# A change to a kernel

A Trainium2 kernel in Tile. Each change is traced through the code before it is run; then its result is given, and at the end why.

## The inputs

From the reference program:

~~~python
kernel_name = 'mk_seq_postln_d1_jaxref_r4_fa05a4'
~~~

The reference program's inputs, by name, type and shape:

~~~text
L0_attn_x: float32 [8, 1024, 256]
L0_attn_Wq: float32 [256, 256]
L0_attn_bq: float32 [256]
L0_attn_Wk: float32 [256, 256]
L0_attn_bk: float32 [256]
L0_attn_Wv: float32 [256, 256]
L0_attn_bv: float32 [256]
L0_attn_Wo: float32 [256, 256]
L0_attn_bo: float32 [256]
L0_ffn_router_w0: float32 [256, 32]
L0_ffn_wg0: float32 [32, 256, 128]
L0_ffn_wu0: float32 [32, 256, 128]
L0_ffn_wd0: float32 [32, 128, 256]
L0_ffn_router_w1: float32 [256, 32]
L0_ffn_wg1: float32 [32, 256, 128]
L0_ffn_wu1: float32 [32, 256, 128]
L0_ffn_wd1: float32 [32, 128, 256]
~~~

## The kernel

This version passes the check below. Parts that the changes do not touch are left out, as marked.

~~~python
from collections import defaultdict
from contextlib import ExitStack, nullcontext
import numpy as np
import concourse.bass as bass
import concourse.tile as tile
from concourse import mybir
from concourse.bass import ds, ts
from concourse.masks import make_identity
from concourse._compat import with_exitstack
F32 = mybir.dt.float32
BF16 = mybir.dt.bfloat16
I32 = mybir.dt.int32
U32 = mybir.dt.uint32
AF = mybir.ActivationFunctionType
ALU = mybir.AluOpType
AX = mybir.AxisListType
P = 128
B, L, D = 8, 1024, 256
H, DH = 16, 16
E, HID, TOPK = 32, 128, 2
NG = H // 4
NTB = L // P
NT = B * NTB
NU = B * NG
CAP = B * L
BLK = 256
NBLK = B * L * TOPK // BLK + E
EPS = 1e-5
SPU = 2 * NTB
SPB = NG * SPU
LEAD = 8
KQ = 96
QPARTS = (0, 1, 2, 0, 1, 0)
KPARTS = (0, 0, 0, 1, 1, 2)
def bc(ap, axis, n):
    ap = ap.unsqueeze(axis)
    shape = list(ap.shape)
    shape[axis] = n
    return ap.to_broadcast(shape)
@with_exitstack
def postln_attn_moe_kernel(ctx: ExitStack, tc: tile.TileContext, x, Wq, bq, Wk, bk, Wv, bv, Wo, bo,
                           rw0, wg0, wu0, wd0, rw1, wg1, wu1, wd1, rope, out):
    nc = tc.nc
    PSUM = bass.MemoryType.PSUM
    const = ctx.enter_context(tc.tile_pool(name="const", bufs=1))
    dram = ctx.enter_context(tc.tile_pool(name="dram", bufs=1, space=bass.MemoryType.DRAM))
    xs = [dram.tile([E * CAP, D], F32, name=f"xs{g}") for g in range(2)]
    ys = [dram.tile([NBLK * BLK, D], F32, name=f"ys{g}") for g in range(2)]
    yd = dram.tile([B * L, D], F32, name="yd")
# ... lines 50 to 56 stand in the diff
        return tc.keep_in_program_order(nc.sync.dma_start(dst, src))
    ident = const.tile([P, P], F32, name="ident")
    make_identity(nc, ident)
    identb = const.tile([P, P], BF16, name="identb")
    nc.vector.tensor_copy(identb, ident)
    ones = const.tile([P, P], F32, name="ones")
    nc.vector.memset(ones, 1.0)
    before = const.tile([P, P], F32, name="before")
    nc.gpsimd.memset(before, 1.0)
    nc.gpsimd.affine_select(out=before, in_=before, compare_op=ALU.is_gt, fill=0.0, base=0,
                            pattern=[[1, P]], channel_multiplier=-1)
    epsc = const.tile([P, 1], F32, name="epsc")
    nc.vector.memset(epsc, EPS)
    iota_e = const.tile([P, E], F32, name="iota_e")
    nc.gpsimd.iota(iota_e, pattern=[[1, E]], base=0, channel_multiplier=0,
                   allow_small_or_imprecise_dtypes=True)
    iota_r = const.tile([P, E], F32, name="iota_r")
    nc.gpsimd.iota(iota_r, pattern=[[BLK, E]], base=0, channel_multiplier=0,
                   allow_small_or_imprecise_dtypes=True)
    iota_p = const.tile([P, 1], F32, name="iota_p")
    nc.gpsimd.iota(iota_p, pattern=[[1, 1]], base=0, channel_multiplier=1,
                   allow_small_or_imprecise_dtypes=True)
    idx_all = const.tile([P, 2, B, 2 * NTB], F32, name="idx_all")
    rank_all = const.tile([P, 2, B, 2 * NTB], F32, name="rank_all")
    wt_all = const.tile([P, 2, B, 2 * NTB], F32, name="wt_all")
    pos_all = const.tile([P, 2, B, 2 * NTB], I32, name="pos_all")
    count = const.tile([P, 2 * E], F32, name="count")
    nc.vector.memset(count, 0.0)
    attn = ExitStack()
    wpool = attn.enter_context(tc.tile_pool(name="wpool", bufs=1))
    cs = wpool.tile([P, 2, L], F32, name="cs")
    wqT = wpool.tile([P, 2, 2, P], F32, name="wqT")
    wkT = wpool.tile([P, 2, 2, P], F32, name="wkT")
    wvT = wpool.tile([P, 2, D], F32, name="wvT")
    woT = wpool.tile([P, 2, D], F32, name="woT")
    wr = wpool.tile([P, 2, 2 * E], F32, name="wr")
    bqc = wpool.tile([P, 2], F32, name="bqc")
    bkc = wpool.tile([P, 2], F32, name="bkc")
    bob = wpool.tile([P, D], F32, name="bob")
    vt = [wpool.tile([P, NTB, H, DH + 1], F32, name=f"vt{i}") for i in range(2)]
    qs = [wpool.tile([KQ + 3, 4, L], BF16, name=f"qs{i}") for i in range(3)]
    ks = [wpool.tile([KQ + 3, 4, L], BF16, name=f"ks{i}") for i in range(3)]
# ... lines 99 to 105 stand in the diff
        return w8.tile([P, 2, L], F32, tag="w8", name=name)
    xin = {}
# ... lines 108 to 132 stand in the diff
                    nc.tensor.transpose(ps[:, ic, ts(oc, P)], wn[name][:, oc, ts(ic, P)], ident)
            for ic in range(2):
                if name in "qk":
                    for a in range(2):
                        nc.vector.tensor_copy(
                            dst[:, ic, a, :].rearrange("p (h i) -> p h i", h=H),
                            ps[:, ic, 0:D].rearrange("p (h a i) -> p h a i", a=2, i=DH // 2)[:, :, a, :])
                else:
                    nc.vector.tensor_copy(dst[:, ic, :], ps[:, ic, 0:D])
        bvr = wl.tile([P, 2, P], F32, name="bvr")
        for c in range(2):
            nc.vector.tensor_scalar_mul(bvr[:, c, :], ones, bvc[:, c : c + 1])
        ps = ps2("psbo")
        for c in range(2):
            nc.tensor.matmul(ps[:, 0, 0:D], bvr[:, c, :], woT[:, c, :], start=(c == 0), stop=(c == 1))
        nc.vector.tensor_tensor(bob, bo1, ps[:, 0, 0:D], ALU.add)
    for i in range(3):
        nc.gpsimd.memset(ks[i][KQ : KQ + 3, :, :], 1.0)
    for v in vt:
        nc.gpsimd.memset(v[:, :, :, DH:], 1.0)
    zero = wpool.tile([P, D], F32, name="zero")
    nc.gpsimd.memset(zero, 0.0)
# ... lines 155 to 160 stand in the diff
            xT[b] = wide(f"xT{b}")
        ps = ps2(f"psx{b}_{half}")
        for t in range(4):
            for ic in range(2):
                nc.tensor.transpose(ps[:, ic, ts(t, P)], xin[b][:, half * 4 + t, ts(ic, P)], ident)
        nc.scalar.copy(xT[b][:, :, ts(half, 512)], ps)
    def project_qk(b, op, half):
        if half == 0:
            raw[b, op] = wide(f"raw{b}_{op}")
        ps = ps2(f"psqk{b}_{op}_{half}")
        w, bias = ((wqT, bqc), (wkT, bkc))[op]
        for a in range(2):
            for ic in range(2):
                nc.tensor.matmul(ps[:, a, :], w[:, ic, a, :], xT[b][:, ic, ts(half, 512)],
                                 start=(ic == 0), stop=(ic == 1))
        for a in range(2):
            nc.scalar.activation(raw[b, op][:, a, ts(half, 512)], ps[:, a, :], AF.Identity,
                                 bias=bias[:, a : a + 1])
    def rotate(b, op, eng):
        r = raw.pop((b, op))
        t = wide(f"rt{b}_{op}")
        cos, sin = cs[:, 0, :], cs[:, 1, :]
        for a in range(2):
            eng.tensor_tensor(t[:, a, :], r[:, a, :], sin, ALU.mult)
        for a in range(2):
# ... lines 186 to 207 stand in the diff
        for t in range(4):
            for ic in range(2):
                nc.tensor.matmul(v4[:, t, :], xT[b][:, ic, ts(half * 4 + t, P)], wvT[:, ic, :],
                                 start=(ic == 0), stop=(ic == 1))
        nc.scalar.copy(vt[b % 2][:, ts(half, 4), :, 0:DH], v4.rearrange("p t (h i) -> p t h i", h=H))
    negm = {}
    def max_tile(m):
        u, k = divmod(m, 4 * NTB)
        t, j = divmod(k, 4)
        if k == 0:
            negm[u] = a2.tile([P, NTB, 4], F32, tag="negm", name=f"negm{u}")
        ps = ps2(f"psm{u}_{k}")
        for half in range(2):
            nc.tensor.matmul(ps[:, half, :], qs[u % 3][0:KQ, j, ts(t, P)],
                             ks[u % 3][0:KQ, j, ts(half, 512)], start=True, stop=True)
        nc.vector.tensor_reduce(negm[u][:, t, j : j + 1], ps.rearrange("p a n -> p (a n)"), AX.X,
                                ALU.max, negate=True)
    negp = {}
    def max_split(u):
        n = negm.pop(u)
        negp[u] = pt = a2.tile([P, NTB, 3, 4], BF16, tag="negp", name=f"negp{u}")
        nc.vector.tensor_copy(pt[:, :, 0, :], n)
        nc.vector.tensor_tensor(n, n, pt[:, :, 0, :], ALU.subtract)
        nc.vector.tensor_copy(pt[:, :, 1, :], n)
        nc.vector.tensor_tensor(pt[:, :, 2, :], n, pt[:, :, 1, :], ALU.subtract)
    def max_turn(u):
        pt = negp.pop(u)
        ps = p2.tile([P, L], BF16, tag="p2", name=f"psn{u}")
        for t in range(NTB):
            nc.tensor.transpose(ps[0:12, ts(t, P)], pt[:, t].rearrange("p s j -> p (s j)"), identb)
        nm = a2.tile([12, L], BF16, tag="nm", name=f"nm{u}")
        nc.scalar.copy(nm, ps[0:12, :])
        load(qs[u % 3][KQ : KQ + 3, :, :], nm)
    es = {}
    def score(u, s, j):
        half, c = divmod(s, NTB)
        if j == 0:
            es[u, s] = a3.tile([P, 4, 512], F32, tag="es", name=f"es{u}_{s}")
        ps = p1.tile([P, 512], F32, tag="p1", name=f"pss{u}_{s}_{j}")
        nc.tensor.matmul(ps, ks[u % 3][:, j, ts(c, P)], qs[u % 3][:, j, ts(half, 512)],
                         start=True, stop=True)
        nc.scalar.activation(es[u, s][:, j, :], ps, AF.Exp, scale=DH ** -0.5)
    def values(u, s):
        half, c = divmod(s, NTB)
        b, g = divmod(u, NG)
        e = es.pop((u, s))
        for j in range(4):
            nc.tensor.matmul(av[ds(32 * j, DH + 1), :], vt[b % 2][:, c, 4 * g + j, :], e[:, j, :],
                             start=(c == 0), stop=(c == NTB - 1))
        if c == NTB - 1:
            ev = a2.tile([P, 512], F32, tag="ev", name=f"ev{u}_{half}")
            nc.scalar.copy(ev, av)
            load(avd[b % 2][ts(g, 4), :, ts(half, 512)], ev)
    def layernorm_stats(pool, rows, n, name):
        st = pool.tile([P, n, 6], F32, tag="bst", name=f"bst{name}")
        mv = pool.tile([P, n, 2], F32, tag="mv", name=f"mv{name}")
        for i in range(n):
            nc.vector.bn_stats(st[:, i, :], rows[:, i, :])
            nc.vector.bn_aggr(mv[:, i, :], st[:, i, :])
# ... lines 267 to 301 stand in the diff
                                     start=(c == 0), stop=(c == 1))
# ... lines 303 to 397 stand in the diff
                    s = 2 * t + k
                    sca = nc.gpsimd.indirect_dma_start(
                        out=xs[g][:, :],
                        out_offset=bass.IndirectOffsetOnAxis(ap=self.spos[:, g, s : s + 1], axis=0),
                        in_=self.rows[:, t, :], in_offset=None)
# ... lines 403 to 430 stand in the diff
    for b in range(1, B):
        s0 = SPB * (b - 1) - 8
        at(s0 - 4, lambda b=b: load_x(b))
        for half in range(2):
            at(s0 + half, lambda b=b, h=half: make_xT(b, h))
            for op in range(2):
                at(s0 + 2 + 4 * op + 2 * half, lambda b=b, o=op, h=half: project_qk(b, o, h))
# ... lines 438 to 471 stand in the diff
        more = m < 4 * NTB * NU
        u, s = divmod(step, SPU)
        live = 0 <= step < NS
        if live:
            score(u, s, 0)
            score(u, s, 1)
        if more:
            max_tile(m)
        if live:
            score(u, s, 2)
            score(u, s, 3)
        if more:
            max_tile(m + 1)
        if step >= 1:
            values(*divmod(step - 1, SPU))
        run(step)
    for step in sorted(todo):
        run(step)
    attn.close()
    dp = ctx.enter_context(tc.tile_pool(name="dp", bufs=1))
    d2 = ctx.enter_context(tc.tile_pool(name="d2", bufs=2))
    nb = dp.tile([P, 2 * E], F32, name="nb")
    big = dp.tile([P, 2 * E, E], F32, name="big")
    nc.vector.tensor_tensor(big, bc(count, 2, E), bc(iota_r, 1, 2 * E), ALU.is_gt)
    nc.vector.tensor_reduce(nb, big, AX.X, ALU.add)
    ends = nb.rearrange("p (g e) -> p g e", g=2)
    step = 1
    while step < E:
        nxt = dp.tile([P, 2, E], F32, name=f"ends{step}")
        nc.vector.tensor_copy(nxt[:, :, 0:step], ends[:, :, 0:step])
        nc.vector.tensor_tensor(nxt[:, :, step:], ends[:, :, step:], ends[:, :, 0 : E - step], ALU.add)
        ends, step = nxt, 2 * step
    first = dp.tile([P, 2, E], F32, name="first")
    nc.vector.tensor_tensor(first, ends, nb.rearrange("p (g e) -> p g e", g=2), ALU.subtract)
    nc.vector.tensor_scalar_mul(first, first, float(BLK))
    cnt = count.rearrange("p (g e) -> p g e", g=2)
    nbv = nb.rearrange("p (g e) -> p g e", g=2)
    lim = dp.tile([P, 2, E], F32, name="lim")
    nc.vector.tensor_scalar(lim, cnt, float(-BLK), 0.0, op0=ALU.add, op1=ALU.max)
    thr = dp.tile([P, 2, E], F32, name="thr")
    nc.vector.tensor_scalar(thr, nbv, -1.0, float(BLK), op0=ALU.add, op1=ALU.mult)
    sh = dp.tile([P, 2, E], F32, name="sh")
    nc.vector.tensor_tensor(sh, thr, lim, ALU.subtract)
    blk = dp.tile([P, 2, 2], I32, name="blk")
    for g in range(2):
        o = dp.tile([P, E], F32, tag="bo", name=f"bo{g}")
        o2 = dp.tile([P, E], F32, tag="bo2", name=f"bo2{g}")
        v = dp.tile([P, 4], F32, tag="bv", name=f"bv{g}")
        nc.vector.tensor_scalar(o, ends[:, g, :], iota_p, None, op0=ALU.is_le)
        nc.vector.tensor_reduce(v[:, 0:1], o, AX.X, ALU.add)
        nc.vector.tensor_scalar_min(v[:, 0:1], v[:, 0:1], float(E - 1))
        nc.vector.tensor_scalar(o, iota_e, v[:, 0:1], None, op0=ALU.is_equal)
        nc.vector.tensor_tensor(o2, o, first[:, g, :], ALU.mult)
        nc.vector.tensor_reduce(v[:, 1:2], o2, AX.X, ALU.add)
        nc.vector.tensor_tensor(o2, o, lim[:, g, :], ALU.mult)
        nc.vector.tensor_reduce(v[:, 2:3], o2, AX.X, ALU.add)
        nc.vector.scalar_tensor_tensor(v[:, 1:2], iota_p, float(BLK), v[:, 1:2], op0=ALU.mult,
                                       op1=ALU.subtract)
        nc.vector.tensor_tensor(v[:, 1:2], v[:, 1:2], v[:, 2:3], ALU.min)
        nc.vector.scalar_tensor_tensor(v[:, 3:4], v[:, 0:1], float(CAP), v[:, 1:2], op0=ALU.mult,
                                       op1=ALU.add)
        nc.vector.tensor_copy(blk[:, g, 0:1], v[:, 0:1])
        nc.vector.tensor_copy(blk[:, g, 1:2], v[:, 3:4])
    yres = dp.tile([P, NT, D], F32, name="yres")
    for b in range(B):
        nc.scalar.dma_start(yres[:, ts(b, NTB), :], ydv[:, ts(b, NTB), :])
    for g in range(2):
        for b in range(0, B, 2):
            ix = idx_all[:, g, b : b + 2, :].rearrange("p b s -> p (b s)")
            rk = rank_all[:, g, b : b + 2, :].rearrange("p b s -> p (b s)")
            n = 4 * NTB
            oh = d2.tile([P, n, E], F32, tag="oh2", name=f"oh2{g}_{b}")
            nc.vector.tensor_tensor(oh, bc(ix, 2, E), bc(iota_e, 1, n), ALU.is_equal)
            look = []
            for i, tab in enumerate((first, thr, sh)):
                pr = d2.tile([P, n, E], F32, tag="pr", name=f"pr{g}_{b}_{i}")
                nc.gpsimd.tensor_tensor(pr, oh, bc(tab[:, g, :], 1, n), ALU.mult)
                sl = d2.tile([P, n], F32, tag=f"sl{i}", name=f"sl{g}_{b}_{i}")
                nc.vector.tensor_reduce(sl, pr, AX.X, ALU.add)
                look.append(sl)
            f, t, h = look
            nc.vector.tensor_tensor(t, rk, t, ALU.is_ge)
            nc.vector.tensor_tensor(h, h, t, ALU.mult)
            nc.vector.tensor_tensor(f, f, h, ALU.add)
            nc.vector.tensor_tensor(pos_all[:, g, b : b + 2, :].rearrange("p b s -> p (b s)"), f, rk,
                                    ALU.add)
    def slot(g, i, k):
        b, t = divmod(i, NTB)
        return bass.IndirectOffsetOnAxis(ap=pos_all[:, g, b, 2 * t + k : 2 * t + k + 1], axis=0)
    w3 = ctx.enter_context(tc.tile_pool(name="w3", bufs=4))
    m3 = ctx.enter_context(tc.tile_pool(name="m3", bufs=3))
    g6 = ctx.enter_context(tc.tile_pool(name="g6", bufs=8))
    px = ctx.enter_context(tc.tile_pool(name="px", bufs=2, space=PSUM))
    pg = ctx.enter_context(tc.tile_pool(name="pg", bufs=3, space=PSUM))
    py = ctx.enter_context(tc.tile_pool(name="py", bufs=2, space=PSUM))
    weights = ((wg0, wu0, wd0), (wg1, wu1, wd1))
    xload = []
    def block(g, n):
        nm = f"{g}_{n}"
        with tc.issue_after(xload[-4]) if len(xload) >= 4 else nullcontext():
            e = nc.sync.value_load(blk[n : n + 1, g, 0:1], min_val=0, max_val=E - 1)
            r0 = nc.sync.value_load(blk[n : n + 1, g, 1:2], min_val=0, max_val=E * CAP - BLK)
        wgu = w3.tile([P, 2, 2, HID], F32, tag="wgu", name=f"wgu{nm}")
        wdt = w3.tile([P, D], F32, tag="wd", name=f"wd{nm}")
        for i in range(2):
            nc.sync.dma_start(wgu[:, i, :, :].rearrange("p j f -> p (j f)"),
                              weights[g][i][ds(e, 1)].rearrange("e (p j) f -> p (e j f)", j=2))
        nc.sync.dma_start(wdt, weights[g][2][ds(e, 1)].rearrange("e p f -> p (e f)"))
        xb = m3.tile([P, 2, D], F32, tag="xb", name=f"xb{nm}")
        ld = nc.sync.dma_start(xb, xs[g][ds(r0, BLK), :].rearrange("(s p) d -> p s d", p=P))
        xload.append(ld.ins)
        ps = px.tile([P, 2, BLK], F32, tag="px", name=f"px{nm}")
        for j in range(2):
            for s in range(2):
                nc.tensor.transpose(ps[:, j, ts(s, P)], xb[:, s, j:D:2], ident)
        xbT = m3.tile([P, 2, BLK], F32, tag="xbT", name=f"xbT{nm}")
        nc.vector.tensor_copy(xbT, ps)
        pgu = pg.tile([P, 2, BLK], F32, tag="pgu", name=f"pgu{nm}")
# ... lines 590 to 592 left out
        hT = m3.tile([P, BLK], F32, tag="hT", name=f"hT{nm}")
        nc.scalar.activation(hT, pgu[:, 0, :], AF.Silu)
        nc.vector.tensor_tensor(hT, hT, pgu[:, 1, :], ALU.mult)
        pyt = py.tile([P, 2, D], F32, tag="py", name=f"py{nm}")
        for s in range(2):
            nc.tensor.matmul(pyt[:, s, :], hT[:, ts(s, P)], wdt, start=True, stop=True)
        yb = m3.tile([P, 2, D], F32, tag="yb", name=f"yb{nm}")
        nc.scalar.copy(yb, pyt)
        nc.scalar.dma_start(ys[g][ts(n, BLK), :].rearrange("(s p) d -> p s d", p=P), yb)
    def combine(g, i):
        b, t = divmod(i, NTB)
        for k in range(2):
            y = g6.tile([P, D], F32, tag="y", name=f"y{g}_{i}_{k}")
            nc.gpsimd.indirect_dma_start(out=y, out_offset=None, in_=ys[g][:, :], in_offset=slot(g, i, k))
            nc.vector.scalar_tensor_tensor(yres[:, i, :], y, wt_all[:, g, b, 2 * t + k : 2 * t + k + 1],
                                           yres[:, i, :], op0=ALU.mult, op1=ALU.add)
# ... lines 609 to 617 left out
    for i in range(0, NT, 4):
        for j in range(i, i + 4):
            combine(1, j)
        rows = yres[:, i : i + 4, :]
        mv = layernorm_stats(m3, rows, 4, f"f{i}")
        o = m3.tile([P, 4, D], F32, tag="o", name=f"o{i}")
        for j in range(4):
            nc.vector.tensor_scalar(o[:, j, :], rows[:, j, :], mv[:, j, 0:1], mv[:, j, 1:2],
                                    op0=ALU.subtract, op1=ALU.mult)
        nc.sync.dma_start(ov[:, i : i + 4, :], o)
def rope_table():
    inv = np.float32(1.0) / np.float32(10000.0) ** (np.arange(0, DH, 2, dtype=np.float32) / np.float32(DH))
    freqs = np.outer(inv, np.arange(L, dtype=np.float32))
    rows = np.stack([np.cos(freqs), np.sin(freqs)], axis=1).astype(np.float32)
    return np.ascontiguousarray(np.tile(rows, (H, 1, 1)))
# ... lines 633 to 635 left out
def kernel(**inputs):
# ... lines 637 to 643 left out
    args.append(nc.dram_tensor("out_0_dram", (B, L, D), F32, kind="ExternalOutput").ap())
# ... lines 645 to 648 left out
~~~

## The check

Each version is built for the chip and then run in the instruction-level simulator with its race detector on. The run must end, and the outputs must be finite and agree with the reference within bounds. A version can fail by a data race, a semaphore race, a deadlock, NaN or inf, wrong values, a read of memory that it has not written, or a refusal by the build. The simulator fills memory that was never written with NaN and refuses most reads of bytes that still belong to an earlier tile. Tile gives a tile its slot at its first write; tiles of one tag take their slots in the order in which the code first writes them, while other ready work may be reordered; a deadlock over slots is found when the kernel is built. The race detector takes semaphore waits and drains, with what follows from them, as order. Queue order serves between TensorE's matmuls and transposes, except in the row-tile case below; on another engine it does not order a compute instruction's write after an earlier compute instruction's read, whatever the distance. It also counts as data races, when nothing orders them, two engines on one PSUM bank and 32-partition quadrant, reads included; two matmuls from different row tiles of one tiling mode into one bank and quadrant; and two Pool instructions in which different Q7 cores both read or both write the same 16 partitions, the cores being counted from each operand's start partition. A wait on an engine's compute instruction covers its earlier compute instructions. Most reads of SBUF or PSUM bytes last written under another tensor's name are refused, padding included.

## Change 1, to the kernel above

~~~diff
--- before.py
+++ after.py
@@ -50,7 +50,7 @@
     qd = [dram.tile([H, 6, DH // 2, 2 * L], BF16, name=f"qd{i}") for i in range(2)]
     kd = [dram.tile([H, 6, DH // 2, 2 * L], BF16, name=f"kd{i}") for i in range(2)]
     avd = [dram.tile([H, 32, L], F32, name=f"avd{i}") for i in range(2)]
-    rzd = [dram.tile([P, P], F32, name=f"rzd{i}") for i in range(2)]
+    rzd = [dram.tile([P, 64], F32, name=f"rzd{i}") for i in range(2)]
     xv = x.rearrange("b l d -> (b l) d").rearrange("(t p) d -> p t d", p=P)
     ydv = yd.rearrange("(t p) d -> p t d", p=P)
     def load(dst, src):
@@ -99,7 +99,8 @@
     p2 = attn.enter_context(tc.tile_pool(name="p2", bufs=2, space=PSUM))
     p1 = attn.enter_context(tc.tile_pool(name="p1", bufs=3, space=PSUM))
     pa = attn.enter_context(tc.tile_pool(name="pa", bufs=1, space=PSUM))
-    w8 = attn.enter_context(tc.tile_pool(name="w8", bufs=5))
+    w8 = attn.enter_context(tc.tile_pool(name="w8", bufs=4))
+    w4 = attn.enter_context(tc.tile_pool(name="w4", bufs=3))
     def ps2(name):
         return p2.tile([P, 2, 512], F32, tag="p2", name=name)
     def wide(name):
@@ -108,25 +109,29 @@
     def load_x(b):
         xin[b] = w8.tile([P, NTB, D], F32, tag="w8", name=f"xin{b}")
         load(xin[b], xv[:, ts(b, NTB), :])
-    load_x(0)
     av = pa.tile([P, 512], F32, name="av")
     nc.vector.memset(av, 0.0)
     with tc.tile_pool(name="wload", bufs=1) as wl:
         wn = {}
-        for name, w in (("q", Wq), ("k", Wk), ("v", Wv), ("o", Wo)):
+        for name in "kqvo":
             wn[name] = wl.tile([P, 2, D], F32, name=f"w{name}")
-            nc.scalar.dma_start(wn[name], w.rearrange("(c p) i -> p c i", p=P))
-        for v, dst in ((bq, bqc), (bk, bkc)):
+        w = {"q": Wq, "k": Wk, "v": Wv, "o": Wo}
+        for name in "kq":
+            nc.scalar.dma_start(wn[name], w[name].rearrange("(c p) i -> p c i", p=P))
+        load_x(0)
+        for v, dst in ((bk, bkc), (bq, bqc)):
             for a in range(2):
                 nc.scalar.dma_start(dst[:, a : a + 1], v.rearrange("(h a i) -> a h i", a=2, i=DH // 2)[a])
-        nc.scalar.dma_start(cs, rope)
+        load(cs, rope)
+        for name in "vo":
+            load(wn[name], w[name].rearrange("(c p) i -> p c i", p=P))
         bvc = wl.tile([P, 2], F32, name="bvc")
-        nc.scalar.dma_start(bvc, bv.rearrange("(c p) -> p c", p=P))
+        load(bvc, bv.rearrange("(c p) -> p c", p=P))
         bo1 = wl.tile([P, D], F32, name="bo1")
-        nc.scalar.dma_start(bo1, bo.partition_broadcast(P))
-        for g, w in enumerate((rw0, rw1)):
-            nc.scalar.dma_start(wr[:, :, ts(g, E)], w.rearrange("(c p) e -> p c e", p=P))
-        for name, dst in (("q", wqT), ("k", wkT), ("v", wvT), ("o", woT)):
+        load(bo1, bo.partition_broadcast(P))
+        for g, r in enumerate((rw0, rw1)):
+            load(wr[:, :, ts(g, E)], r.rearrange("(c p) e -> p c e", p=P))
+        for name, dst in (("k", wkT), ("q", wqT), ("v", wvT), ("o", woT)):
             ps = ps2(f"wT{name}")
             for ic in range(2):
                 for oc in range(2):
@@ -155,6 +160,11 @@
     a1 = attn.enter_context(tc.tile_pool(name="a1", bufs=1))
     a2 = attn.enter_context(tc.tile_pool(name="a2", bufs=2))
     a3 = attn.enter_context(tc.tile_pool(name="a3", bufs=3))
+    ptp = attn.enter_context(tc.tile_pool(name="ptp", bufs=4))
+    def zeros(g, q):
+        dst = xs[g].rearrange("(e n) d -> n e d", e=E)
+        for i in range(BLK // P):
+            load(dst[ts(i, P), ts(q, 8), :], bc(zero, 1, 8))
     xT, raw, tmp = {}, {}, {}
     def make_xT(b, half):
         if half == 0:
@@ -186,22 +196,21 @@
             eng.tensor_tensor(r[:, a, :], r[:, a, :], cos, ALU.mult)
         eng.tensor_tensor(r[:, 0, :], r[:, 0, :], t[:, 1, :], ALU.subtract)
         eng.tensor_tensor(r[:, 1, :], r[:, 1, :], t[:, 0, :], ALU.add)
-        pt = a1.tile([P, 3, 2, L], BF16, tag="pt", name=f"pt{b}_{op}")
-        raw[b, op] = pt
-        eng.tensor_copy(pt[:, 0], r)
-        eng.tensor_tensor(r, r, pt[:, 0], ALU.subtract)
-        eng.tensor_copy(pt[:, 1], r)
-        eng.tensor_tensor(pt[:, 2], r, pt[:, 1], ALU.subtract)
-    def store_parts(b, op):
-        pt = raw.pop((b, op))
+        h, m, l = raw[b, op] = [ptp.tile([P, 2, L], BF16, tag="pt", name=f"pt{b}_{op}_{i}") for i in range(3)]
+        eng.tensor_copy(h, r)
+        eng.tensor_tensor(r, r, h, ALU.subtract)
+        eng.tensor_copy(m, r)
+        eng.tensor_tensor(l, r, m, ALU.subtract)
+    def store_parts(b, op, heads):
+        pt = raw[b, op]
         dst, parts = ((qd, QPARTS), (kd, KPARTS))[op]
-        for i, part in enumerate(parts):
-            load(dst[b % 2][:, i], pt[:, part].rearrange("p a t -> p (a t)"))
-    def load_stack(u):
+        rows = ds(heads.start * 8, len(heads) * 8)
+        for i in sorted(range(6), key=lambda i: parts[i]):
+            load(dst[b % 2][heads.start : heads.stop, i], pt[parts[i]][rows].rearrange("p a t -> p (a t)"))
+    def load_stack(u, op):
         b, g = divmod(u, NG)
-        for src, dst in ((qd, qs), (kd, ks)):
-            load(dst[u % 3][0:KQ],
-                              src[b % 2][ts(g, 4)].rearrange("h b i (a t) -> (b i a) h t", a=2))
+        src, dst = ((qd, qs), (kd, ks))[op]
+        load(dst[u % 3][0:KQ], src[b % 2][ts(g, 4)].rearrange("h b i (a t) -> (b i a) h t", a=2))
     def project_v(b, half):
         ps = ps2(f"psv{b}_{half}")
         v4 = ps.rearrange("p a (c d) -> p (a c) d", d=D)
@@ -267,35 +276,37 @@
         nc.scalar.activation(mv[:, :, 1], mv[:, :, 1], AF.Sqrt, bias=epsc)
         nc.vector.reciprocal(mv[:, :, 1], mv[:, :, 1])
         return mv
-    S = 2 * NTB
+    NH = NTB // 2
+    S = 2 * NH
     class Tail:
-        def __init__(self, b):
-            self.b = b
+        def __init__(self, b, half):
+            self.b, self.half = b, half
+            self.nm = f"{b}_{half}"
+            self.tiles = ds(b * NTB + half * NH, NH)
+            self.slots = ts(half, S)
         def load_rows(self):
-            b = self.b
-            self.rows = a2.tile([P, NTB, D], F32, tag="rows", name=f"rows{b}")
-            load(self.rows, xv[:, ts(b, NTB), :])
+            self.rows = a2.tile([P, NH, D], F32, tag="rows", name=f"rows{self.nm}")
+            load(self.rows, xv[:, self.tiles, :])
         def add_bo(self):
-            nc.gpsimd.tensor_tensor(self.rows, self.rows, bc(bob, 1, NTB), ALU.add)
+            nc.gpsimd.tensor_tensor(self.rows, self.rows, bc(bob, 1, NH), ALU.add)
         def sums(self):
-            b = self.b
-            self.z = a1.tile([P, P], F32, tag="z", name=f"z{b}")
-            load(self.z, avd[b % 2][:, DH, :].rearrange("h (t n) -> h t n", n=P))
-            self.at = wide(f"at{b}")
+            src = avd[self.b % 2][:, :, ts(self.half, 512)]
+            self.z = a1.tile([P, 64], F32, tag="z", name=f"z{self.nm}")
+            load(self.z, src[:, DH, :].rearrange("h (t n) -> h t n", n=64))
+            self.at = w4.tile([P, 2, 512], F32, tag="w4", name=f"at{self.nm}")
             for c in range(2):
-                load(self.at[:, c, :], avd[b % 2][ts(c, 8), 0:DH, :])
+                load(self.at[:, c, :], src[ts(c, 8), 0:DH, :])
         def inverse(self):
-            b = self.b
+            rz = rzd[self.half]
             nc.vector.reciprocal(self.z, self.z)
-            load(rzd[b % 2], self.z)
-            self.rz = wide(f"rz{b}")
+            load(rz, self.z)
+            self.rz = w4.tile([P, 2, 512], F32, tag="w4", name=f"rz{self.nm}")
             for c in range(2):
-                src = rzd[b % 2].rearrange("(h t) n -> h (t n)", h=H)[ts(c, 8)]
-                load(self.rz[:, c, :], bc(src, 1, DH))
+                load(self.rz[:, c, :], bc(rz.rearrange("(h t) n -> h (t n)", h=H)[ts(c, 8)], 1, DH))
         def scale(self):
             nc.vector.tensor_tensor(self.at, self.at, self.rz, ALU.mult)
         def out_proj(self, t):
-            ps = ps2(f"pso{self.b}_{t}")
+            ps = ps2(f"pso{self.nm}_{t}")
             for i in range(2):
                 for c in range(2):
                     nc.tensor.matmul(ps[:, i, 0:D], self.at[:, c, ts(t + i, P)], woT[:, c, :],
@@ -303,95 +314,89 @@
             r = self.rows[:, t : t + 2, :]
             nc.vector.tensor_tensor(r, ps[:, :, 0:D], r, ALU.add)
         def stats(self):
-            self.mv = layernorm_stats(a2, self.rows, NTB, f"a{self.b}")
+            self.mv = layernorm_stats(a2, self.rows, NH, f"a{self.nm}")
         def norm(self):
-            for i in range(NTB):
+            for i in range(NH):
                 nc.gpsimd.tensor_scalar(self.rows[:, i, :], self.rows[:, i, :], self.mv[:, i, 0:1],
                                         self.mv[:, i, 1:2], op0=ALU.subtract, op1=ALU.mult)
         def keep(self):
-            load(ydv[:, ts(self.b, NTB), :], self.rows)
-        def logits(self, half):
-            b = self.b
-            if half == 0:
-                self.lg = a1.tile([P, NTB, 2 * E], F32, tag="lg", name=f"lg{b}")
-            ps = ps2(f"pst{b}_{half}")
-            for t in range(4):
+            load(ydv[:, self.tiles, :], self.rows)
+        def logits(self):
+            ps = ps2(f"pst{self.nm}")
+            for t in range(NH):
                 for ic in range(2):
-                    nc.tensor.transpose(ps[:, ic, ts(t, P)], self.rows[:, half * 4 + t, ts(ic, P)], ident)
-            yT = a1.tile([P, 2, 512], F32, tag="scr", name=f"yT{b}_{half}")
+                    nc.tensor.transpose(ps[:, ic, ts(t, P)], self.rows[:, t, ts(ic, P)], ident)
+            self.yT = yT = w4.tile([P, 2, 512], F32, tag="w4", name=f"yT{self.nm}")
             nc.scalar.copy(yT, ps)
-            pl = ps2(f"psl{b}_{half}")
-            for t in range(4):
+        def logits_b(self):
+            self.lg = a1.tile([P, NH, 2 * E], F32, tag="lg", name=f"lg{self.nm}")
+            pl = ps2(f"psl{self.nm}")
+            for t in range(NH):
                 for ic in range(2):
-                    nc.tensor.matmul(pl[:, 0, ts(t, 2 * E)], yT[:, ic, ts(t, P)], wr[:, ic, :],
+                    nc.tensor.matmul(pl[:, 0, ts(t, 2 * E)], self.yT[:, ic, ts(t, P)], wr[:, ic, :],
                                      start=(ic == 0), stop=(ic == 1))
-            nc.scalar.copy(self.lg[:, ts(half, 4), :].rearrange("p t e -> p (t e)"), pl[:, 0, 0 : 8 * E])
+            nc.scalar.copy(self.lg.rearrange("p t e -> p (t e)"), pl[:, 0, 0 : NH * 2 * E])
         def softmax(self):
             lg = self.lg.rearrange("p t (g e) -> p (t g) e", g=2)
-            m = a1.tile([P, S], F32, tag="rm", name=f"rm{self.b}")
+            m = a1.tile([P, S], F32, tag="rm", name=f"rm{self.nm}")
             nc.vector.tensor_reduce(m, lg, AX.X, ALU.max)
             nc.vector.tensor_tensor(lg, lg, bc(m, 2, E), ALU.subtract)
             nc.scalar.activation(lg, lg, AF.Exp)
             nc.vector.tensor_reduce(m, lg, AX.X, ALU.add)
             nc.vector.reciprocal(m, m)
             nc.vector.tensor_tensor(lg, lg, bc(m, 2, E), ALU.mult)
-        def top(self, q):
-            if q == 0:
-                self.m8 = a1.tile([P, S, 8], F32, tag="m8", name=f"m8{self.b}")
-                self.i8 = a1.tile([P, S, 8], U32, tag="i8", name=f"i8{self.b}")
+        def top(self):
+            self.m8 = a1.tile([P, S, 8], F32, tag="m8", name=f"m8{self.nm}")
+            self.i8 = a1.tile([P, S, 8], U32, tag="i8", name=f"i8{self.nm}")
             lg = self.lg.rearrange("p t (g e) -> p (t g) e", g=2)
-            for s in range(4 * q, 4 * q + 4):
+            for s in range(S):
                 nc.vector.max(self.m8[:, s, :], lg[:, s, :])
                 nc.vector.max_index(self.i8[:, s, :], self.m8[:, s, :], lg[:, s, :])
         def chosen(self):
             b = self.b
             def by_group(a):
-                return a[:, :, b, :].rearrange("p g (t k) -> p g t k", k=2)
+                return a[:, :, b, self.slots].rearrange("p g (t k) -> p g t k", k=2)
             def by_group8(a):
                 return a[:, :, 0:2].rearrange("p (t g) k -> p g t k", g=2)
             for g in range(2):
-                nc.gpsimd.tensor_copy(by_group(idx_all)[:, g], by_group8(self.i8)[:, g])
+                nc.vector.tensor_copy(by_group(idx_all)[:, g], by_group8(self.i8)[:, g])
                 nc.gpsimd.tensor_scalar_mul(by_group(wt_all)[:, g], by_group8(self.m8)[:, g], 0.5)
-            self.oh = oh = a1.tile([P, 2, S, E], F32, tag="scr", name=f"oh{b}")
+            self.oh = oh = a1.tile([P, 2, S, E], F32, tag="oh", name=f"oh{self.nm}")
             for g in range(2):
-                nc.vector.tensor_tensor(oh[:, g], bc(idx_all[:, g, b, :], 2, E), bc(iota_e, 1, S),
-                                        ALU.is_equal)
+                nc.vector.tensor_tensor(oh[:, g], bc(idx_all[:, g, b, self.slots], 2, E),
+                                        bc(iota_e, 1, S), ALU.is_equal)
         def ranks_a(self):
-            b = self.b
             oh = self.oh.rearrange("p g (t k) e -> p g t k e", k=2)
-            self.c = c = a1.tile([P, NTB, 2, E], F32, tag="lg", name=f"rc{b}")
-            self.cum = cum = a1.tile([P, NTB + 1, 2 * E], F32, tag="rcum", name=f"rcum{b}")
+            self.c = c = a1.tile([P, NH, 2, E], F32, tag="rc", name=f"rc{self.nm}")
+            self.cum = cum = a1.tile([P, NH + 1, 2 * E], F32, tag="rcum", name=f"rcum{self.nm}")
             for g in range(2):
-                nc.gpsimd.tensor_tensor(c[:, :, g, :], oh[:, g, :, 0, :], oh[:, g, :, 1, :], ALU.add)
+                nc.vector.tensor_tensor(c[:, :, g, :], oh[:, g, :, 0, :], oh[:, g, :, 1, :], ALU.add)
             cf = c.rearrange("p t g e -> p t (g e)")
-            nc.gpsimd.memset(cum[:, 0, :], 0.0)
-            for t in range(NTB):
-                nc.gpsimd.tensor_tensor(cum[:, t + 1, :], cum[:, t, :], cf[:, t, :], ALU.add)
+            nc.vector.memset(cum[:, 0, :], 0.0)
+            for t in range(NH):
+                nc.vector.tensor_tensor(cum[:, t + 1, :], cum[:, t, :], cf[:, t, :], ALU.add)
         def ranks_b(self):
             b, oh, c, cum = self.b, self.oh, self.c, self.cum
-            ps = ps2(f"psk{b}")
-            flat = ps[:, 0, :]
+            ps = ps2(f"psk{self.nm}")
+            n = NH * 2 * E
+            flat = ps[:, 0, 0:n]
             nc.tensor.matmul(flat, before, c.rearrange("p t g e -> p (t g e)"), start=True, stop=False)
-            nc.tensor.matmul(flat, ones, cum[:, 0:NTB, :].rearrange("p t e -> p (t e)"),
+            nc.tensor.matmul(flat, ones, cum[:, 0:NH, :].rearrange("p t e -> p (t e)"),
                              start=False, stop=True)
-            nc.tensor.matmul(ps[:, 1, 0 : 2 * E], ones, cum[:, NTB, :], start=True, stop=True)
+            nc.tensor.matmul(ps[:, 1, 0 : 2 * E], ones, cum[:, NH, :], start=True, stop=True)
             r = c.rearrange("p t g e -> p t (g e)")
-            nc.vector.tensor_tensor(r, flat.rearrange("p (t e) -> p t e", t=NTB), bc(count, 1, NTB),
+            nc.vector.tensor_tensor(r, flat.rearrange("p (t e) -> p t e", t=NH), bc(count, 1, NH),
                                     ALU.add)
             nc.vector.tensor_tensor(count, count, ps[:, 1, 0 : 2 * E], ALU.add)
-        def ranks_c(self):
-            b, oh, c = self.b, self.oh, self.c
+            spos = self.spos = a1.tile([P, 2, S], I32, tag="spos", name=f"spos{self.nm}")
             for g in range(2):
                 o = oh[:, g].rearrange("p (t k) e -> p t k e", k=2)
                 for k in range(2):
-                    nc.gpsimd.tensor_tensor(o[:, :, k, :], o[:, :, k, :], c[:, :, g, :], ALU.mult)
-        def ranks_d(self):
-            b, oh = self.b, self.oh
-            spos = self.spos = a1.tile([P, 2, S], I32, tag="spos", name=f"spos{b}")
-            for g in range(2):
-                nc.vector.tensor_reduce(rank_all[:, g, b, :], oh[:, g], AX.X, ALU.add)
-                nc.vector.scalar_tensor_tensor(spos[:, g, :], idx_all[:, g, b, :], float(CAP),
-                                               rank_all[:, g, b, :], op0=ALU.mult, op1=ALU.add)
+                    nc.vector.tensor_tensor(o[:, :, k, :], o[:, :, k, :], c[:, :, g, :], ALU.mult)
+                rk = rank_all[:, g, b, self.slots]
+                nc.vector.tensor_reduce(rk, oh[:, g], AX.X, ALU.add)
+                nc.vector.scalar_tensor_tensor(spos[:, g, :], idx_all[:, g, b, self.slots], float(CAP), rk,
+                                               op0=ALU.mult, op1=ALU.add)
         def scatter(self, t):
             for g in range(2):
                 for k in range(2):
@@ -403,28 +408,25 @@
                     tc.declare_no_dep(sca.ins, group=f"scatter{g}", reason="each row has a slot of its own")
                     tc.add_to_no_dep_group(f"scatter{g}", sca.ins)
         def tasks(self):
-            yield -5, self.load_rows
-            yield -3, self.add_bo
+            yield -6, self.load_rows
+            yield -4, self.add_bo
             yield 0, self.sums
             yield 2, self.inverse
-            yield 5, self.scale
-            for i in range(NTB // 2):
-                yield 8 + 2 * i, lambda i=i: self.out_proj(2 * i)
-            yield 16, self.stats
-            yield 17, self.norm
-            yield 20, self.keep
-            yield 22, lambda: self.logits(0)
-            yield 24, lambda: self.logits(1)
-            yield 26, self.softmax
-            for q in range(4):
-                yield 28 + q, lambda q=q: self.top(q)
-            yield 32, self.chosen
-            yield 34, self.ranks_a
-            yield 38, self.ranks_b
-            yield 39, self.ranks_c
-            yield 41, self.ranks_d
-            for t in range(NTB):
-                yield 43 + 2 * t, lambda t=t: self.scatter(t)
+            yield 4, self.scale
+            yield 5, lambda: self.out_proj(0)
+            yield 7, lambda: self.out_proj(2)
+            yield 9, self.stats
+            yield 10, self.norm
+            yield 12, self.keep
+            yield 13, self.logits
+            yield 14, self.logits_b
+            yield 15, self.softmax
+            yield 17, self.top
+            yield 18, self.chosen
+            yield 19, self.ranks_a
+            yield 20, self.ranks_b
+            for t in range(NH):
+                yield 22 + 2 * t, lambda t=t: self.scatter(t)
     todo = defaultdict(list)
     def at(step, task):
         todo[step].append(task)
@@ -438,34 +440,37 @@
             at(SPB * (b - 1) + 2 + 2 * half, lambda b=b, h=half: project_v(b, h))
         for op in range(2):
             at(s0 + 6 + 6 * op, lambda b=b, o=op: rotate(b, o, nc.gpsimd))
-            at(s0 + 20 + 14 * op, lambda b=b, o=op: store_parts(b, o))
+            at(s0 + 20 + 14 * op, lambda b=b, o=op: store_parts(b, o, range(H)))
     for u in range(2, NU):
-        at(SPU * (u - 2), lambda u=u: load_stack(u))
+        for op in range(2):
+            at(SPU * (u - 2), lambda u=u, o=op: load_stack(u, o))
     for u in range(NU):
         at(SPU * u - LEAD, lambda u=u: max_split(u))
         at(SPU * u - LEAD + 1, lambda u=u: max_turn(u))
     for b in range(B):
-        for s, task in Tail(b).tasks():
-            at(SPB * (b + 1) + s, task)
+        for half in range(2):
+            for s, task in Tail(b, half).tasks():
+                at(SPB * (b + 1) - NTB * (1 - half) + 1 + s, task)
     def run(step):
         for task in todo.pop(step, []):
             task()
     for half in range(2):
         make_xT(0, half)
-    for op in range(2):
+    for op in (1, 0):
         for half in range(2):
             project_qk(0, op, half)
+    for op in (1, 0):
         rotate(0, op, nc.vector)
-        store_parts(0, op)
-    load_stack(0)
-    load_stack(1)
+        store_parts(0, op, range(4))
+        load_stack(0, op)
+        store_parts(0, op, range(4, H))
+    for op in (1, 0):
+        load_stack(1, op)
     for half in range(2):
         project_v(0, half)
-    for g in range(2):
-        for e0 in range(0, E, 8):
-            load(xs[g].rearrange("(e n) d -> n e d", e=E)[0:P, e0 : e0 + 8, :], bc(zero, 1, 8))
-            load(xs[g].rearrange("(e n) d -> n e d", e=E)[P : 2 * P, e0 : e0 + 8, :],
-                              bc(zero, 1, 8))
+    for i in range(8):
+        g, q = divmod(i, 4)
+        at(8 * i, lambda g=g, q=q: zeros(g, q))
     NS = SPU * NU
     for step in range(-SPU - LEAD, NS + 1):
         m = 2 * (step + SPU + LEAD)
~~~

### Trace

1. Hunks in order.
 - `rzd` becomes `[P, 64]`.
 - Pool `w8` goes from 5 to 4 slots; pool `w4` with 3 is new.
 - Start-up loads: some weights move from `nc.scalar.dma_start` to `load`, `load_x(0)` moves later, and k comes before q.
 - Pool `ptp` (4 slots) and the function `zeros` are new.
 - `rotate` makes three `pt` tiles; `store_parts` takes a head range; `load_stack` takes `op`.
 - `Tail` works on a half batch (`NH` = 4, `S` = 8). The tags `z`, `w4`, `lg`, `oh`, `rc`, `rcum`, `m8`, `i8`, `spos`, `rows` are touched.
 - Some rank work moves from GpSimd to Vector. The schedule is new, the prologue order changes, and the zero stores are spread over steps 0 to 56.

2. Start-up names. `wn` is filled for all of "kqvo" before any load, and `w` is now a dict read only as `w[name]`. The router loop uses `r`. k and q arrive by the scalar queue; v, o, `bvc`, `bo1`, `wr` and `cs` by `load`, defined above. Each tile is loaded before the transposes, `bvr` or `bob` read it, and Tile makes the waits. Only HBM to SBUF copies without cast move, so sync may carry them.

3. Can the four slots of `w8` deadlock? First writes for b = 0: xin0, xT0, raw0_1, raw0_0 fill four. `rt0_1` needs a release: xin0 is last read in `make_xT(0, 1)`, earlier in the code. `rt0_0` follows the end of `rotate(0, 1)`, which frees raw0_1 and rt0_1. For b ≥ 1, with s0 = 64(b-1)-8: xin at s0-4, xT at s0, raw_0 at s0+2, raw_1 at s0+6, then rt_0 at s0+6 takes xin's slot, released at s0+1. rt_1 at s0+12 takes what `rotate(b, 0)` freed. `at` and `rz` no longer use this pool. Every needed release stands earlier in the code.

4. `ptp`: three tiles per rotate, four slots. Prologue: op 1 takes three, op 0's h takes the fourth, and m waits for op 1's stores of h, traced before `rotate(0, 0)`. For b ≥ 1, `rotate(b, 1)` is at s0+12 but `store_parts(b, 0)` is at s0+20, later in the code. Does this close a cycle?
 The store needs only `rotate(b, 0)` and the earlier loads of the ordered sync chain. Those loads between s0+12 and s0+20 are `load_stack`, `nm`, `ev`, `zeros` and the first half tail's `keep`. That `keep` comes at s0+13 and needs `norm` at s0+11, before `rotate(b, 1)`. The second tail's `norm` is at s0+19, but its `keep` at s0+21 is behind the store. No load ahead of the store waits on `rotate(b, 1)`, so the slots come free and m and l follow.

5. `store_parts` indices. For range(4), `rows` = ds(0, 32) and dst is heads 0 to 3 by 8 by 2048: 32 rows. For range(4, 16) it is ds(32, 96). The partition order `(h i)` set by `p (h i)` in the weight copy agrees. `parts[i]` picks h, m or l; sorting changes only the issue order. `raw[b, op]` is now read, not popped, and stays the list; `rotate` pops only the raw tile, under a fresh b. `load_stack(0, op)` reads heads 0 to 3 just stored, and `load_stack(1, op)` heads 4 to 7 after the rest. DRAM tile dependences order the completion.
 For later batches, op 1 stores at 64b-38 and the first `load_stack` of the batch is at 64b-32.

6. When may a half tail read `avd`? The base is 64(b+1) - 8(1-half) + 1: 64b+57 and 64b+65. `values` for unit 4b+3, half 0, last chunk (s = 7) runs at step 64b+56; half 1 at 64b+64. Both stores are traced before the matching `sums`. `src[:, DH, :]` is 16 by 512, cut as 16, 8, 64: 8192 elements, equal to z's 128 by 64. `at[:, c, :]` is 128 by 512 from 8, 16, 512.
 `rz` views back as 16 by 512, eight heads broadcast over 16 rows. The layout is consistent.

7. `w4` with three slots, in first-half steps: at0 at 0, rz0 at 2, freed after `scale` (4) and `out_proj(2)` (7). at1 at 8, rz1 at 10, rz1 freed at 12. yT0 at 13, freed by `logits_b` at 14; at1 freed at 15; yT1 at 21. At most three live, each release ahead of its need.

8. Single-slot tags of `a1` with tails 8 steps apart. z: 0 to 2. lg: 14 to 17, next 22. m8 and i8: 17 to 18, next 25. oh: 18 to 20, next 26. rc and rcum: 19 to 20, next 27. spos: 20 to the last scatter at 22+6 = 28, while the second tail's `ranks_b` is at 8+20 = 28, the same step. Is the order inverted? Tasks are appended with half 0 before half 1 for one b, so `scatter(3)` runs first in `run`, then the new `spos` is first written. It closes by the loop `for half in range(2)`.
 `rows` has two slots: loads at -6, 2 and 58; the first tail ends at 28.

9. Shapes of the tail. `lg` is P, 4, 64, seen as 8 rows of 32; `m` is P, 8. `by_group` takes slots half·8 to half·8+7, so slot 2t+k with global t = 4·half + local t, which `combine` reads as `2 * t + k`. `scatter` reads `self.rows[:, t, :]` and slot 2t+k of the local `spos`, t from 0 to 3. `flat` is 256 columns, matching c (4·2·32) and `cum[:, 0:NH]`; the total goes to `ps[:, 1, ...]`, another bank, so its start does not clear the first group's bits.
 Per the Trainium skill's PSUM page, `first_mm` clears bits, not data. So the successive groups in `pl`, each complete before the next start, keep their sums.

10. Values. `r` gets `flat` plus `count` before `count` is advanced; tails reach `ranks_b` at 64b+77 and 64b+85, so ranks stay unique and cumulative. `cum` is cleared, then summed for t = 0 to 3. Moving `idx_all`, c and cum to Vector reads only SBUF; PSUM operands appear one per Vector instruction (`flat`, `ps[:, 1, ...]`). All operands start at partition 0, so the two-quadrant hang is not in play. GpSimd still touches only SBUF.

11. `zeros`: i = 0 to 7 gives g = 0, 1 and q = 0 to 3, each with both 128-row halves, the same 256 rows per expert as before. The last is at step 56; the first scatter is at 57+22 = 79, and the store precedes it in the trace, outside the scatter's no-dependence group. Both touch `xs[g]`, so the write-after-write is tracked.

12. Space per partition: w8 -8192, w4 +12288, pt -12288 and ptp +16384, rows -8192, scr -4096 and oh +2048, lg -1024, rc +1024, rcum -1024, and small tiles shrink. The sum is negative. PSUM pools do not change. While `wl` is open the sum is 4 KiB higher, but the pools opened later (`es` alone 24 KiB) outweigh `wl`.

13. Last steps: the final tail has base 513 and runs in `for step in sorted(todo)`, before `attn.close()`. `yres` loads follow every `keep`, and `load_rows` and `keep` use the same `self.tiles`.

14. Weighing. No fault was found. The riskiest access is the first write of m in `rotate(b, 1)`, which needs a slot freed by a store traced later; it closes because `store_parts(b, 0)` and the loads ahead of it need nothing from that rotate. Second is `spos` at the shared step, closed by insertion order. Forecast: the version should pass, with slot deadlock the main remaining risk.

Verdict before the run: it passes the check (chance of passing: 88 in 100).

### Result

The version passed the check.

## Why change 1 passed

A near version deadlocked:

~~~text
DeadlockException: Deadlock detected!
Tile rcum0_1_3301 (needed by I-3304, InstMemset from kernel.py::375) is waiting for a slot of tag 'rcum' of pool 'a1' (bufs=1); all of that tag's slots are held by rcum0_0_2981.
Tile pt0_0_1_299 (needed by I-303, InstTensorCopy from kernel.py::202) is waiting for a slot of tag 'pt' of pool 'ptp' (bufs=4); all of that tag's slots are held by pt0_0_0_298, pt0_1_0_277, pt0_1_1_278, pt0_1_2_279.
If the tiles on a line above must be live at the same time, raise bufs= for their tag or give some of them another tag.
  line 651, in kernel: with tile.TileContext(nc) as tc:
~~~

From that version to this one:

~~~diff
--- before.py
+++ after.py
@@ -464,5 +464,4 @@
         store_parts(0, op, range(4))
         load_stack(0, op)
-    for op in (1, 0):
         store_parts(0, op, range(4, H))
     for op in (1, 0):
~~~

The easiest place to break is the prologue. `ptp` has four slots, and each `rotate` writes three `pt` tiles. `rotate(0, 1)` takes three and h of `rotate(0, 0)` takes the fourth, so m needs a slot that op 1 has given up.

An op 1 tile is released only after its last reader, and that is `store_parts(0, op, range(4, H))`. In the passing version this line stands in the same loop trip, after `load_stack(0, op)`. Both of op 1's stores therefore precede `rotate(0, 0)` in the code.

The near version put that line in a second `for op in (1, 0):` loop. Op 1's last store then came after op 0's `store_parts(0, op, range(4))`, which reads op 0's m. Stores go through `load`, which returns `tc.keep_in_program_order(nc.sync.dma_start(dst, src))`. So m waited for op 1's last store, which stood behind a store of m.

The message shows this: `pt0_0_1_299` waits, and `pt0_0_0_298`, `pt0_1_0_277`, `pt0_1_1_278` and `pt0_1_2_279` hold the slots. The `rcum` line is likely only work stalled further on.

The rule comes from the code (program order of `load`, `bufs=4`) and the message: the reads that free a slot must not be queued behind a use of the tile waiting for it.

The trace in hindsight. The forecast was right. Step 4 decided it: "m waits for op 1's stores of h, traced before `rotate(0, 0)`". That is the very order the near version broke, although for the prologue the step did not spell out the part that `load`'s fixed order plays.

One detail of step 4 is false: it lists "`load_stack`" among the loads between s0+12 and s0+20. With s0 = 64(b-1)-8, `load_stack` runs at multiples of 16, so at s0+8 and s0+24. The conclusion stands.

Step 14 ranked the later batches' m above the prologue's. The pass settles the slot doubts for `pt`, `w8`, `w4` and `spos`. Nothing about timing on a chip is settled (not run).

To carry over. When a change splits stores that are kept in program order, or moves them around tile writes that share a small tag, check that the last store freeing a slot is queued before any store that reads the tile waiting for that slot.
